# A change to a kernel

A Trainium2 kernel in raw Bass. Each change is traced through the code before it is run; then its result is given, and at the end why.

## The inputs

The reference program's inputs, by name, type and shape:

~~~text
x: float32 [2, 1024, 256]
cond_256: float32 [2, 64]
mask_SxS_bk1: bool [1024, 1024]
L0_cond_rms_w: float32 [256]
L0_cond_wg_W: float32 [256, 8]
L0_cond_wg_b: float32 [8]
L0_cond_gg_W: float32 [64, 8]
L0_cond_gg_b: float32 [8]
L0_cond_W1: float32 [8, 256, 512]
L0_cond_b1: float32 [8, 512]
L0_cond_W2: float32 [8, 512, 512]
L0_cond_b2: float32 [8, 512]
L0_cond_W3: float32 [8, 512, 256]
L0_cond_b3: float32 [8, 256]
L0_attn_Wqkv: float32 [256, 768]
L0_attn_bqkv: float32 [768]
L0_attn_Wg: float32 [256, 682]
L0_attn_bg: float32 [682]
L0_attn_Wu: float32 [256, 682]
L0_attn_bu: float32 [682]
L0_attn_Wd: float32 [682, 256]
L0_attn_bd: float32 [256]
L0_attn_g1: float32 [256]
L0_attn_b1: float32 [256]
L0_attn_g2: float32 [256]
L0_attn_b2: float32 [256]
L0_cond2_Wq: float32 [256, 256]
L0_cond2_Wk: float32 [256, 256]
L0_cond2_Wv: float32 [256, 256]
L0_cond2_Wo: float32 [256, 256]
L0_cond2_rms_scale: float32 [256]
L0_cond2_Wc: float32 [512, 64]
L0_cond2_bc: float32 [512]
L0_ffn_gate_w: float32 [16, 256]
L0_ffn_w_gate: float32 [16, 256, 128]
L0_ffn_w_up: float32 [16, 256, 128]
L0_ffn_w_down: float32 [16, 128, 256]
L0_ffn_sw_gate: float32 [256, 128]
L0_ffn_sw_up: float32 [256, 128]
L0_ffn_sw_down: float32 [128, 256]
~~~

## The kernel

This version passes the check below. Parts that the changes do not touch are left out, as marked.

~~~python
import math
from contextlib import ExitStack
import concourse.bass as bass
from concourse import mybir
ALU = mybir.AluOpType
ACT = mybir.ActivationFunctionType
F32 = mybir.dt.float32
F32R = mybir.dt.float32r
BF16 = mybir.dt.bfloat16
I32 = mybir.dt.int32
U32 = mybir.dt.uint32
U8 = mybir.dt.uint8
AX = mybir.AxisListType
P = 128
GT = 512
# ... lines 16 to 24 left out
    def link(self, ins):
        self.k += 1
        ins.then_inc(self.sem, 1)
        self.eng.wait_ge(self.sem, self.base + self.k)
def adaln_block(nc, d, out):
    T, D = d["x"].shape
    B = d["cond"].shape[0]
    S = T // B
    C = d["cond"].shape[1]
    NT, KC, G = T // P, D // P, T // GT
    TG = GT // P
# ... lines 36 to 38 left out
    F = d["Wg"].shape[1]
    FC = -(-F // P)
    FR = F - (FC - 1) * P
# ... lines 42 to 46 left out
    QT = S // P
    KB = 32
    NKB = S // KB
    with ExitStack() as ctx:
# ... lines 51 to 66 left out
        dve_chain = Chain(None, sem("dve_chain"))
# ... lines 68 to 78 left out
        def stage_experts1(held, la_raw, la_in, la_w, la_split, la_rows, la_rin, spare, la_head):
# ... lines 80 to 88 left out
            names = ("whi", "x0in", "xin", "xset", "xturned", "xhi", "xsplit", "hps", "evac", "hhi", "hsplit", "hdve",
                     "ops", "oadd", "stored", "zeroed")
# ... lines 91 to 111 left out
            with ExitStack() as st:
# ... lines 113 to 335 left out
                def _(act):
# ... lines 337 to 342 left out
                    def logits_out(g):
                        act.wait_ge(flat, g + 1)
                        act.activation(lgT[:, g * GT:(g + 1) * GT], ps[(0, 2, 5, 6)[g]][0:E1, :], ACT.Copy).then_inc(flat_out, 1)
# ... lines 346 to 360 left out
                    def weights_hi(par, c, loads):
                        o, o_end, n = CHUNKS[c]
                        act.wait_ge(win[n], 16 * loads)
                        act.activation(half_of(par, 0, c), raw[:, o:o_end], ACT.Copy).then_inc(whi, 1)
# ... lines 365 to 378 left out
                    def rows_hi(n):
                        act.wait_ge(xturned, n + 1)
                        act.activation(xs[0][:, :, :], ps[5][:, :].rearrange("p (k t) -> p k t", k=KC),
                                       ACT.Copy).then_inc(xhi, 1)
# ... lines 383 to 475 left out
                def _(dve):
# ... lines 477 to 530 left out
                    ch.link(dve.tensor_reduce(nt[:, :], over[:, :, :], AX.X, ALU.add))
                    ch.link(dve.scalar_tensor_tensor(out=tri8[:, :, :], in0=nt[:, :].unsqueeze(1).to_broadcast([P, E1, E1]), scalar=1.0,
                                                     in1=tri8[:, :, :], op0=ALU.max, op1=ALU.mult))
                    ch.link(dve.tensor_reduce(bt[:, :], tri8[:, :, :], AX.X, ALU.add))
# ... lines 535 to 539 left out
                    ch.link(dve.tensor_reduce(pf[:, :, :], ohr[:, :, :, :], AX.X, ALU.add))
# ... lines 541 to 588 left out
                    ch.link(dve.tensor_reduce(sm[:, :], top[:, :, :], AX.X, ALU.add))
# ... lines 590 to 653 left out
        def ff_up(pe, w, s, done):
            g, m = s // FC, s % FC
# ... lines 656 to 670 left out
        def query_high(act, q_hi, u, ready, done, before=0):
            m, g = query_of(u)
            act.wait_ge(ready, before + u + 1)
            act.activation(q_hi[:, m, g * GT:(g + 1) * GT].bitcast(F32R), query_bank(u), ACT.Copy).then_inc(done, 1)
        def query_low(dve, q_hi, q_lo, u, ready, done, before=0):
# ... lines 676 to 679 left out
        def stage_linear_attention(qp, ff_raw, ff_in, ff_w, ff_b, ff_head, la_rin, w, wsp, bkv, gb, second, la_head):
# ... lines 681 to 692 left out
            with ExitStack() as st:
# ... lines 694 to 731 left out
                def _(sp):
# ... lines 733 to 738 left out
                    for v, s_ in zip(ff_b, ("bg", "bu")):
                        sp.dma_start(v[:, 0:FC - 1], d[s_ + "_cols"]).then_inc(ff_bin, 16)
                        sp.dma_start(v[0:FR, FC - 1:FC], d[s_][(FC - 1) * P:F].rearrange("(p a) -> p a", a=1),
# ... lines 742 to 839 left out
                def _(act):
                    def halves(g):
                        act.wait_ge(gathered[g], 16 * 2)
                        for i in range(g * TG, (g + 1) * TG):
                            act.activation(y[:, i, :], y[:, i, :], ACT.Copy, scale=top2[:, i, 0:1]).then_inc(half, 1)
                    def hi(n):
                        k, sl = split_at(n)
                        act.wait_ge(turned, n0 + n + 1)
                        act.activation(act_hi[:, k, sl], turned_bank(n), ACT.Copy).then_inc(hi_done, 1)
# ... lines 849 to 856 left out
                    def query_hi(n):
                        m, sl = split_at(n)
                        act.wait_ge(qsum, n + 1)
                        act.activation(qp[0][:, m, sl], qr_sb[:, n % 2, :], ACT.Copy).then_inc(qhi, 1)
                    def keys(i):
# ... lines 862 to 864 left out
                        act.activation(kt_s[i % KT][0][:, D:2 * D], ps[3 + i % 2][:, D:2 * D], ACT.Copy).then_inc(vhi, 1)
# ... lines 866 to 870 left out
                    def sums_out(b):
                        act.wait_ge(kvps, (b + 1) * NB)
                        for c in range(KC):
                            if b:
                                act.wait_ge(kvdone, (b - 1) * KC + c + 1)
                            act.activation(kv32[:, c, :], ps[5 + c][:, 0:LW], ACT.Copy).then_inc(kvout, 1)
# ... lines 877 to 879 left out
                    for n in range(2):
                        act.wait_ge(ff_in[n], 16)
                        act.activation(ff_w[n][0][:, :, 0:F], ff_raw[n][:, :, :], ACT.Copy).then_inc(ff_hi, 1)
# ... lines 883 to 910 left out
                def _(pool):
# ... lines 912 to 918 left out
                    for n in range(2):
                        pool.memset(ff_b[n][:, FC - 1:FC], 0.0).then_inc(ones, 1)
                    pool.memset(minus[:, :], -1.0).then_inc(ones, 1)
                    for n in range(2):
                        for half_ in range(2):
                            pool.memset(ff_w[n][half_][:, :, F:FC * P].bitcast(F32), 0.0)
# ... lines 925 to 1071 left out
        def stage_feed_forward(qp, raw, mask_rows, mask_home, w, b_, ff_head, pj_raw, pj_in, xk, gb, free, wq, qsplit, qps, q_hi, qhi, rawd, at):
# ... lines 1073 to 1076 left out
            sil, h32d, hhi, hsp = (sem(f"ff_{x}") for x in ("silu", "h32", "hhi", "hsplit"))
            ops, used, rreq, root, normed = (sem(f"ff_{x}") for x in ("ops", "used", "rreq", "root", "normed"))
# ... lines 1079 to 1084 left out
            with ExitStack() as st:
                def sbl(name, shape, dt=F32):
                    return st.enter_context(nc.sbuf_tensor(name, shape, dt))
                wd = [sbl(f"ff_wd{h}", [P, FC, D], F32R) for h in "hl"]
                sl_sb, h32 = sbl("ff_silusb", [P, 2, GT]), sbl("ff_h32sb", [P, 2, GT])
                HS = KC * T // GT
                hh = [v[:, :, :].rearrange("p k t -> p (k t)").rearrange("p (m t) -> p m t", t=GT) for v in qp]
# ... lines 1092 to 1096 left out
                NS = G * FC
                COUNTED = {g * FC + m: (g - 1) * 4 + n for g in (1, 2) for n, m in enumerate((0, 2, 3, 5))}
                assert len(COUNTED) == QT
                L1 = G - 1
                def low_part(eng, s):
                    eng.wait_ge(hhi, s + 1)
                    eng.tensor_tensor(hh[1][:, s % HS, :], h32[:, s % 2, :], hh[0][:, s % HS, :], ALU.subtract).then_inc(hsp, 1)
                @block.sync
                def _(sp):
                    sp.wait_ge(padded, 1)
                    sp.dma_start(rawd[:, 0:FC - 1, :],
                                 d["Wd"][0:(FC - 1) * P].rearrange("(c p) n -> p c n", p=P)).then_inc(d_in, 16)
                    sp.dma_start(rawd[0:FR, FC - 1, :], d["Wd"][(FC - 1) * P:F]).then_inc(d_in, 16)
# ... lines 1110 to 1115 left out
                    for n, rows_of in enumerate(mask_rows):
                        sp.dma_start(mask_home(n).bitcast(I32),
                                     d["mask"].rearrange("(q p) t -> p q t", p=P)[:, rows_of, :]).then_inc(mask_in[n], 16)
                @block.tensor
                def _(pe):
                    def up(s):
                        if s > 2:
                            pe.wait_ge(h32d, s - 1 if s > 3 else 1)
                        ff_up(pe, w, s, hps)
                    def down(g):
                        if g == 0:
                            pe.wait_ge(wsp, 1)
                        pe.wait_ge(hsp, (g + 1) * FC)
                        for j in range(TG):
                            i = g * TG + j
                            if i >= 2:
                                pe.wait_ge(used, i - 1)
                            for n, (m, (a, b)) in enumerate((m, p) for m in range(FC) for p in PASSES):
                                last = pe.matmul(ps[4 + i % 2][:, 0:D], hh[a][:, (g * FC + m) % HS, j * P:(j + 1) * P],
                                                 wd[b][:, m, :], start=n == 0, stop=n == 3 * FC - 1)
                            last.then_inc(ops, 1)
                            if g == L1 - 1 and j == 0:
                                count_keys()
                            if g == L1 and j == 1:
                                turn(g - 1)
                    def count_keys():
                        pe.wait_ge(at_ones, 1)
                        pe.wait_ge(seen, 1)
                        pe.wait_ge(lo_done, n0 + KC)
                        pe.matmul(ps[7][:, 0:NKB], at.one[:, :], at.keys[:, :], start=True, stop=True).then_inc(counts_ps, 1)
                    def turn(g):
                        if g == L1 - 1:
                            pe.wait_ge(joined, 1)
                        else:
                            pe.wait_ge(normed, g + 1)
                        if g == 1:
                            pe.wait_ge(seen, 2)
                        for k in range(KC):
                            if g:
                                pe.wait_ge(lo_done, n0 + (g - 1) * KC + k + 1)
                            for j in range(TG):
                                last = pe.transpose(ps[6 + k % 2][:, j * P:(j + 1) * P],
                                                    y[:, g * TG + j, k * P:(k + 1) * P], ident[:, :])
                            last.then_inc(turned, 1)
                    def turn_last(j):
                        if j < TG - 1:
                            pe.wait_ge(joined, j + 2)
                        else:
                            pe.wait_ge(normed, L1)
                        for k in range(KC):
                            last = pe.transpose(ps[6 + k % 2][:, j * P:(j + 1) * P],
                                                y[:, L1 * TG + j, k * P:(k + 1) * P], ident[:, :])
                            if j == TG - 1:
                                last.then_inc(turned, 1)
                    for g in range(G):
                        for m in range(2, FC):
                            up(g * FC + m)
                        if g + 1 < G:
                            for m in range(2):
                                up((g + 1) * FC + m)
                            down(g)
                            if g:
                                turn(g - 1)
                    pe.wait_ge(qsplit, 2)
                    for u in range(KC):
                        pe.wait_ge(h32d, NS - 1 + u)
                        query_product(pe, wq, u, qps)
                    down(L1)
                    for u in range(KC, 2 * KC):
                        query_product(pe, wq, u, qps)
                    pe.wait_ge(lo_done, n0 + L1 * KC)
                    for j in range(TG):
                        turn_last(j)
                @block.scalar
                def _(act):
                    def hi(g):
                        sl = slice(g * GT, (g + 1) * GT)
                        for k in range(KC):
                            act.wait_ge(turned, n0 + g * KC + k + 1)
                            act.activation(act_hi[:, k, sl], ps[6 + k % 2], ACT.Copy).then_inc(hi_done, 1)
                    def take_root(g):
                        sl = slice(g * TG, (g + 1) * TG)
                        act.wait_ge(rreq, g + 1)
                        act.activation(rstd[:, sl], rstd[:, sl], ACT.Sqrt).then_inc(root, 1)
                    act.wait_ge(bin_, 16 * 4)
                    for s in range(NS):
                        g, m = s // FC, s % FC
                        act.wait_ge(hps, 2 * s + 1)
                        if s >= 2:
# ... lines 1205 to 1210 stand in the diff
                            norm_group(act, y, g - 1, rstd, shift, shifted, scaled)
                        if g >= 2 and m == 1:
                            hi(g - 2)
                        if g == 1 and m == FC - 1:
                            act.wait_ge(pj_in, 48)
                            act.activation(wq[0][:, :, :], pj_raw[:, 0, :, :], ACT.Copy).then_inc(qsplit, 1)
                        if g == L1 and m == 2:
                            act.activation(at.identb[:, :], ident[:, :], ACT.Copy).then_inc(at.ready, 1)
                    for u in range(KC):
                        query_high(act, q_hi, u, qps, qhi)
                    act.wait_ge(hps, 2 * NS)
                    for n, home in enumerate((at.wk, at.wv)):
                        act.activation(home[0], pj_raw[:, n + 1, :, :], ACT.Copy).then_inc(at.weights, 1)
                    for i in range(L1 * TG, NT):
                        if i == NT - 1:
                            query_high(act, q_hi, KC, qps, qhi)
                        act.wait_ge(rreq, L1 + i - L1 * TG + 1)
                        act.activation(rstd[:, i:i + 1], rstd[:, i:i + 1], ACT.Sqrt).then_inc(root, 1)
                        if i == L1 * TG + 1:
                            hi(L1 - 1)
                        if i < NT - 1:
                            act.wait_ge(inverted, i - L1 * TG + 1)
                            act.activation(y[:, i, :], y[:, i, :], ACT.Copy, scale=rstd[:, i:i + 1]).then_inc(spread, 1)
                    act.activation(at.idle[:, :], ident[:, 0:1], ACT.Exp)
                    hi(L1)
                    query_high(act, q_hi, KC + 1, qps, qhi)
                @block.gpsimd
                def _(pool):
                    def constants():
                        pool.memset(at.one[:, :], 1.0).then_inc(at_ones, 1)
                        pool.iota(at.rank[:, :], pattern=[[1, NKB]], base=0, channel_multiplier=0,
                                  allow_small_or_imprecise_dtypes=True).then_inc(at_ones, 1)
                        owns = ((at.own8, HC, HD), (at.own4, HB, KB))
                        for own, heads, size in owns:
                            pool.memset(own[:, :], 1.0).then_inc(at_ones, 1)
                        pool.wait_ge(at_ones, 4)
                        for own, heads, size in owns:
                            pool.affine_select(out=own[:, :], in_=own[:, :], compare_op=ALU.is_ge, fill=0.0,
                                               base=0, pattern=[[-size, heads]], channel_multiplier=1).then_inc(at_ones, 1)
                        pool.wait_ge(at_ones, 6)
                        for own, heads, size in owns:
                            pool.affine_select(out=own[:, :], in_=own[:, :], compare_op=ALU.is_ge, fill=0.0,
                                               base=size - 1, pattern=[[size, heads]], channel_multiplier=-1).then_inc(at_ones, 1)
                        pool.memset(at.mx[:, :, :], 3.0 * MASKED).then_inc(at_ones, 1)
                        pool.wait_ge(at_ones, 8)
                        for b in range(B):
                            pool.tensor_tensor(at.vb[:, b, :, :, HD], at.own4[:, :].unsqueeze(1).to_broadcast([P, 4, HB]),
                                               at.one[:, 0:4 * HB].rearrange("p (n h) -> p n h", n=4), ALU.mult).then_inc(at.ready, 1)
                    pool.memset(rawd[:, FC - 1, :], 0.0).then_inc(padded, 1)
                    for s in range(NS):
                        g, m = s // FC, s % FC
                        if s < NS - 2:
                            low_part(pool, s)
                        if g == 2 and m == 0:
                            pool.wait_ge(qsplit, 1)
                            pool.tensor_tensor(wq[1][:, :, :], pj_raw[:, 0, :, :], wq[0][:, :, :], ALU.subtract).then_inc(qsplit, 1)
                        if g == 1 and m == 2:
                            constants()
                        if m % 2 and s < 4 * G:
                            r = s // 2 // 2
                            sl = slice(r * TG, (r + 1) * TG)
                            if s // 2 % 2 == 0:
                                pool.wait_ge(gin, 48)
                                pool.tensor_tensor(y[:, sl, :], y[:, sl, :], group_rows(gb[:, 2, :]), ALU.add).then_inc(biased, 1)
                            else:
                                pool.wait_ge(xin[r], 16)
                                pool.tensor_tensor(xk[:, sl, :], xk[:, sl, :], group_rows(gb[:, 1, :]), ALU.add).then_inc(xbiased, 1)
                    sl = slice((L1 - 1) * TG, L1 * TG)
                    pool.wait_ge(scaled, L1)
                    pool.tensor_tensor(y[:, sl, :], y[:, sl, :], group_rows(gb[:, 0, :]), ALU.mult).then_inc(gained, 1)
                    pool.wait_ge(gained, 1)
                    pool.wait_ge(xbiased, L1)
                    pool.tensor_tensor(y[:, sl, :], y[:, sl, :], xk[:, sl, :], ALU.add).then_inc(joined, 1)
                    for n, home in enumerate((at.wk, at.wv)):
                        pool.wait_ge(at.weights, n + 1)
                        pool.tensor_tensor(home[1], pj_raw[:, n + 1, :, :], home[0], ALU.subtract).then_inc(at.wsp, 1)
                    pool.wait_ge(xbiased, G)
                    for j in range(TG - 1):
                        i = L1 * TG + j
                        pool.wait_ge(spread, j + 1)
                        pool.tensor_tensor(y[:, i, :], y[:, i, :], xk[:, i, :], ALU.add).then_inc(joined, 1)
                @block.vector
                def _(dve):
                    ch = dve_chain.on(dve)
                    def hidden(s):
                        m = s % FC
                        dve.wait_ge(sil, s + 1)
                        dve.wait_ge(hps, 2 * s + 2)
                        if s >= 2:
                            dve.wait_ge(hsp, s if s == NS - 1 else s - 1)
# ... lines 1301 to 1310 stand in the diff
                        sl = slice(g * GT, (g + 1) * GT)
                        for k in range(KC):
                            dve.wait_ge(hi_done, n0 + g * KC + k + 1)
                            dve.tensor_tensor(act_lo[:, k, sl], ps[6 + k % 2], act_hi[:, k, sl],
                                              ALU.subtract).then_inc(lo_done, 1)
                    def add(g):
                        dve.wait_ge(biased, g + 1)
                        for i in range(g * TG, (g + 1) * TG):
                            dve.wait_ge(ops, i + 1)
                            dve.tensor_tensor(y[:, i, :], ps[4 + i % 2][:, 0:D], y[:, i, :], ALU.add).then_inc(used, 1)
                            if g == L1 - 1 and i % TG < TG - 1:
                                (live_count, live_order, live_list)[i % TG]()
                        for i in range(g * TG, (g + 1) * TG):
                            dve.wait_ge(used, i + 1)
                            last = dve.bn_stats(stats[:, i, :], y[:, i, :])
                        ch.link(last)
                        for i in range(g * TG, (g + 1) * TG):
                            last = dve.bn_aggr(mv[:, i, :], stats[:, i, :])
                        ch.link(last)
                        sl = slice(g * TG, (g + 1) * TG)
                        norm_root(ch, rreq, mv[:, sl, 1], rstd[:, sl], 1e-5)
                    def count(q):
                        n = 0 if q < mask_rows[0].stop else 1
                        dve.wait_ge(mask_in[n], 16)
                        dve.tensor_reduce(free[:, q, :], mask_home(n)[:, q - mask_rows[n].start, :].bitcast(U8)
                                          .rearrange("p (j t) -> p j t", t=KB), AX.X, ALU.add)
                    def norm(g):
                        shift_group(ch, g, mv, rstd, shift, root, shifted)
                    def gain(g):
                        dve.wait_ge(scaled, g + 1)
                        dve.wait_ge(xbiased, g + 1)
                        gain_group(ch, y, g, gb[:, 0, :], xk[:, g * TG:(g + 1) * TG, :]).then_inc(normed, 1)
                    def add_last(j):
                        i = L1 * TG + j
                        dve.wait_ge(ops, i + 1)
                        dve.tensor_tensor(y[:, i, :], ps[4 + i % 2][:, 0:D], y[:, i, :], ALU.add).then_inc(used, 1)
                        dve.wait_ge(used, i + 1)
                        ch.link(dve.bn_stats(stats[:, i, :], y[:, i, :]))
                        ch.link(dve.bn_aggr(mv[:, i, :], stats[:, i, :]))
                        norm_root(ch, rreq, mv[:, i:i + 1, 1], rstd[:, i:i + 1], 1e-5)
                    def norm_last(j):
                        i = L1 * TG + j
                        ch.link(dve.scalar_tensor_tensor(out=y[:, i, :], in0=y[:, i, :], scalar=mv[:, i, 0:1], in1=gb[:, 0, :],
                                                         op0=ALU.subtract, op1=ALU.mult))
                        dve.wait_ge(root, L1 + j + 1)
                        if j < TG - 1:
                            dve.reciprocal(rstd[:, i:i + 1], rstd[:, i:i + 1]).then_inc(inverted, 1)
                            return
                        ch.link(dve.reciprocal(rstd[:, i:i + 1], rstd[:, i:i + 1]))
                        dve.scalar_tensor_tensor(out=y[:, i, :], in0=y[:, i, :], scalar=rstd[:, i:i + 1], in1=xk[:, i, :],
                                                 op0=ALU.mult, op1=ALU.add).then_inc(normed, 1)
                    def free_keys():
                        ch.link(dve.tensor_scalar(free[:, :, :], free[:, :, :], -1.0, float(KB), ALU.mult, ALU.add))
                        dve.tensor_reduce(at.keys[:, :], free[:, :, :].rearrange("p q j -> p j q"), AX.X, ALU.add).then_inc(seen, 1)
                        ch.link(dve.tensor_reduce(at.cnt[:, :], free[:, :, :], AX.X, ALU.add))
                        ch.link(dve.reciprocal(at.pen[:, :], at.cnt[:, :]))
                        dve.tensor_scalar(at.pen[:, :], at.pen[:, :], 0.0, None, ALU.mult).then_inc(at.penned, 1)
                    def live_count():
                        dve.wait_ge(counts_ps, 1)
                        dve.wait_ge(at_ones, 2)
                        dve.tensor_scalar(at.lv[:, :], ps[7][:, 0:NKB], 0.0, None, ALU.is_gt).then_inc(seen, 1)
                        dve.wait_ge(seen, 2)
                        ch.link(dve.tensor_reduce(at.nl[:, :], at.lv[:, :], AX.X, ALU.add))
                        ch.link(dve.tensor_scalar(at.nl[:, :], at.nl[:, :], 1.0, None, ALU.max))
                        ch.link(dve.tensor_copy(at.n_live[:, :], at.nl[:, :]))
                        ch.link(dve.tensor_scalar(at.rb[:, :], at.lv[:, :], 1000.0, -900.0, ALU.mult, ALU.add))
                        ch.link(dve.tensor_tensor(at.rb[:, :], at.rb[:, :], at.rank[:, :], ALU.subtract))
                    def live_order():
                        for n in range(NKB // 8):
                            eight = slice(n * 8, (n + 1) * 8)
                            ch.link(dve.max(at.srt[:, eight], at.rb[:, :]))
                            if n + 1 < NKB // 8:
                                ch.link(dve.match_replace(out=at.rb[:, :], in_to_replace=at.srt[:, eight], in_values=at.rb[:, :], imm_value=-5000.0))
                    def live_list():
                        ch.link(dve.tensor_scalar(at.srt[:, :], at.srt[:, :], -1.0, 100.0, ALU.mult, ALU.add))
                        ch.link(dve.tensor_scalar(at.rb[:, :], at.srt[:, :], float(NKB), None, ALU.is_lt))
                        ch.link(dve.tensor_tensor(at.srt[:, :], at.srt[:, :], at.rb[:, :], ALU.mult))
                        dve.tensor_copy(at.live_at[:, :], at.srt[:, :]).then_inc(at.counted, 1)
                    for s in range(NS):
                        g, m = s // FC, s % FC
                        hidden(s)
                        if g == L1 and m == 0:
                            free_keys()
                        if s == 2:
                            dve.wait_ge(d_in, 32)
                            weights_split(dve, ch, [(rawd[:, :, :], wd[0][:, :, :], wd[1][:, :, :])], wsp)
                        if g and m == 1:
                            add(g - 1)
                            if g >= 2:
                                lo(g - 2)
                        if g and m == 2:
                            norm(g - 1)
                        if g in range(1, L1) and m == 4:
                            gain(g - 1)
                        if s in COUNTED:
                            count(COUNTED[s])
                    dve.wait_ge(biased, G)
                    dve.wait_ge(xbiased, G)
                    for u in range(KC):
                        query_low(dve, q_hi, at.q_lo, u, qhi, at.qlo)
                    for j in range(TG):
                        add_last(j)
                        norm_last(j)
                        if j == 1:
                            lo(L1 - 1)
                    query_low(dve, q_hi, at.q_lo, KC, qhi, at.qlo)
                    lo(L1)
        OU, OD, NW2 = KC * H2, 2 * KC * H2, 2 * KC * H2 + D
        def load_expert2(sp, raw, win, e, slot):
# ... lines 1420 to 1423 left out
        def stage_attention(q_hi, homes, mask_rows, mask_home, v_tok, wq, qps, qhi, at, load_ahead, pre, loaded, e2_raw, e2_in):
# ... lines 1425 to 1434 left out
            names = ("sil", "csb", "mod", "wsp", "ops", "copied", "sq", "rreq", "root", "normed", "sq2",
                     "rturned", "rhi", "rlo", "gsq", "groot", "gnormed", "gps", "gsp", "lps", "zin", "zout", "root2", "flat", "flatout")
            (sil, csb, modp, owsp, ops, copied, sq, rreq, root, normed, sq2,
             rturned, rhi, rlo, gsq, groot, gnormed, gps, gsp, lps, zin, zout, root2, lflat, flat_out) = (sem(f"cd_{x}") for x in names)
            names = ("dve", "hps", "sil", "h32", "hhi", "hsp", "ops", "used", "out")
            dch, hps, esil, h32d, hhi, hsp, eops, used, stored = (sem(f"e2_{x}") for x in names)
            LAG = 2
            SP_ = 2 * G
            HS = 4
# ... lines 1444 to 1448 left out
            with ExitStack() as st:
# ... lines 1450 to 1454 left out
                kt = [sbl(f"at_kt{h}", [P, KC * B, KB], F32R) for h in "hl"]
                mb = sbl("at_mb", [P, QT, KB], BF16)
# ... lines 1457 to 1472 left out
                hh = [v.rearrange("p (m t) -> p m t", t=GT) for v in
                      (q_hi[:, :, :].rearrange("p k t -> p (k t)")[:, h * HS * GT:(h + 1) * HS * GT] for h in range(2))]
# ... lines 1475 to 1477 left out
                sl_sb, h32 = take(2, GT), take(2, GT)
# ... lines 1479 to 1521 left out
                def _(pe):
                    def project_keys(j):
                        pe.wait_ge(xhi, j + 1)
                        pe.wait_ge(xlo, j + 1)
                        for c in range(KC):
                            for i, (k, (w_, x_)) in enumerate((k, p) for k in range(KC) for p in PASSES):
                                last = pe.matmul(ps[7][:, c * B * KB:(c + 1) * B * KB], wk[w_][:, k, c * P:(c + 1) * P],
# ... lines 1529 to 1535 left out
                    def scores(j, i):
# ... lines 1537 to 1541 left out
                        pe.matmul(bank, identb[:, :], mb[:, u, :].unsqueeze(1).to_broadcast([P, NH, KB]), start=True, stop=False)
# ... lines 1543 to 1545 left out
                        for a, h in ((0, 0), (1, 0), (0, 1)):
                            for c in range(KC):
                                last = pe.matmul(bank[:, c * HC * KB:(c + 1) * HC * KB], (q_hi, q_lo)[a][:, c, i * P:(i + 1) * P],
# ... lines 1549 to 1597 left out
                    def turn(g, first_bank, done, free, n):
                        if first_bank == 0:
                            pe.wait_ge(rows_set, n_blocks * NI + g * TG)
                        for k in range(KC):
                            if g:
                                pe.wait_ge(free, n + (g - 1) * KC + k + 1)
# ... lines 1604 to 1607 left out
                    def product(g):
                        pe.wait_ge(lo_done, n0 + (g + 1) * KC)
                        for i in tiles_of(g):
# ... lines 1611 to 1615 left out
                            last.then_inc(ops, 1)
# ... lines 1617 to 1637 left out
                    def up(s, step, e):
# ... lines 1639 to 1641 left out
                        for v, (o, bank) in enumerate(((0, ps[s % 2]), (OU, ps[2 + s % 2]))):
                            pe.wait_ge((esil, h32d)[v], step + 1)
# ... lines 1644 to 1677 left out
                    def down(s, step):
                        par = (s // G) % 2
                        pe.wait_ge(hsp, step + 1)
                        for j in range(TG):
                            pe.wait_ge(used, step * TG + j + 1)
                            for n, (a, b) in enumerate(PASSES):
                                last = pe.matmul(ps[4 + j][:, 0:D], hh[a][:, s % HS, j * P:(j + 1) * P],
# ... lines 1685 to 1698 left out
                def _(act):
                    act.nop().then_inc(ptc, 2)
                    def block_hi(j):
                        jt = block_at(act, j)
                        act.activation(xt[0], act_hi[:, :, :].rearrange("p k (b s) -> p (k b) s", b=B)
                                       [:, :, bass.ds(jt * KB, KB)].unsqueeze(2).to_broadcast([P, KC * B, 4, KB]), ACT.Copy).then_inc(xhi, 1)
                    def mask_block(j):
                        jt = block_at(act, j)
                        for part, rows_of in enumerate(mask_rows):
                            last = act.activation(mb[:, rows_of, :], mask_home(part).bitcast(U8)[:, :, bass.ds(jt * KB, KB)],
                                                  ACT.Copy, scale=MASKED)
                        last.then_inc(mb_set, 1)
                    def keys_hi(j):
                        act.wait_ge(kps, j + 1)
                        act.activation(kt[0][:, :, :].rearrange("p n t -> p (n t)"), ps[7][:, 0:KC * B * KB], ACT.Copy).then_inc(khi, 1)
# ... lines 1714 to 1719 left out
                    def weights_out(j, i):
# ... lines 1721 to 1723 left out
                        act.activation(pT[:, i % 2, :], ps[3 + i % 2], ACT.Copy).then_inc(ptc, 1)
# ... lines 1725 to 1741 left out
                    def hi(g, banks, wait, done, n):
                        sl = slice(g * GT, (g + 1) * GT)
                        for k in range(KC):
                            act.wait_ge(wait, n + g * KC + k + 1)
                            act.activation(act_hi[:, k, sl], ps[banks + k % 2], ACT.Copy).then_inc(done, 1)
                    def logits_out(g):
                        act.wait_ge(lflat, g + 1)
                        act.activation(lgT[:, g * GT:(g + 1) * GT], ps[7][0:E2, :], ACT.Copy).then_inc(flat_out, 1)
                    def squares(g, ready, per, sums, done):
                        for i in tiles_of(g):
                            if per and i % TG == TG // 2 and g + 1 < G:
                                hi(g + 1, 0, turned, hi_done, n0)
                            if per and i % 2 == 0:
                                for j in (i, i + 1):
                                    act.wait_ge(ops, j + 1)
                                    act.activation(xc[:, j, :], ps[2 + j % 2][:, 0:D], ACT.Copy).then_inc(copied, 1)
# ... lines 1758 to 1786 left out
                    def body(s, step, *_):
# ... lines 1788 to 1790 left out
                        act.wait_ge(h32d, step + 1)
# ... lines 1792 to 1794 left out
                def _(pool):
# ... lines 1796 to 1832 left out
                    def body(s, step, *_):
                        if s is None:
                            return
                        pool.wait_ge(hhi, step + 1)
                        pool.tensor_tensor(hh[1][:, s % HS, :], h32[:, s % 2, :], hh[0][:, s % HS, :],
# ... lines 1838 to 1840 left out
                def _(dve):
# ... lines 1842 to 1846 left out
                    def block_lo(j):
                        jt = block_at(dve, j)
                        dve.tensor_copy(xt[1], act_lo[:, :, :].rearrange("p k (b s) -> p (k b) s", b=B)
                                        [:, :, bass.ds(jt * KB, KB)].unsqueeze(2).to_broadcast([P, KC * B, 4, KB])).then_inc(xlo, 1)
                    def keys_lo(j):
                        dve.wait_ge(khi, j + 1)
                        dve.tensor_tensor(kt[1][:, :, :].rearrange("p n t -> p (n t)"), ps[7][:, 0:KC * B * KB],
                                          kt[0][:, :, :].rearrange("p n t -> p (n t)"), ALU.subtract).then_inc(klo, 1)
                    def spread_keys(j, b):
                        dve.wait_ge(klo, j + 1)
                        for h in range(2):
                            last = dve.tensor_tensor(ks[h].rearrange("p (c b) h t -> p b c h t", b=B)[:, b],
                                                     kt[h][:, :, :].rearrange("p (c b) t -> p b c t", b=B)[:, b].unsqueeze(2).to_broadcast([P, KC, HC, KB]),
                                                     own8[:, :].unsqueeze(1).unsqueeze(3).to_broadcast([P, KC, HC, KB]), ALU.mult)
# ... lines 1861 to 1865 left out
                    def maximum(j, i):
                        dve.wait_ge(sps, j * NI + i + 1)
                        dve.tensor_reduce(mn[:, i, :], ps[i % 3].rearrange("p (h t) -> p h t", t=KB), AX.X, ALU.max).then_inc(red, 1)
# ... lines 1869 to 1871 left out
                    def shift(j, i):
# ... lines 1873 to 1875 left out
                        dve.tensor_tensor(z[:, i % 3, :].rearrange("p (h t) -> p h t", t=KB), ps[i % 3].rearrange("p (h t) -> p h t", t=KB),
                                          mn[:, i, :].unsqueeze(2).to_broadcast([P, NH, KB]), ALU.subtract).then_inc(zed, 1)
# ... lines 1878 to 1928 left out
                    def hidden(s, step, later):
# ... lines 1930 to 1933 left out
                        dve.tensor_tensor(h32[:, s % 2, :], ps[2 + s % 2][:, :], sl_sb[:, s % 2, :],
                                          ALU.mult).then_inc(h32d, 1)
                        dve.wait_ge(h32d, step + 3)
                        dve.tensor_copy(hh[0][:, s % HS, :], h32[:, s % 2, :]).then_inc(hhi, 1)
                    dve.nop().then_inc(h32d, 2)
# ... lines 1939 to 1990 left out
                    ch.link(dve.tensor_reduce(sm[:, :], top[:, :, :], AX.X, ALU.add))
# ... lines 1992 to 2032 left out
        free = sb("at_free", [P, QT, NKB])
        ff_raw = [sb(f"ff_raw{n}", [P, KC, F]) for n in range(2)]
        mask_rows = (slice(0, QT // 2 + 1), slice(QT // 2 + 1, QT))
        def mask_home(n):
            words = (mask_rows[n].stop - mask_rows[n].start) * (S // 4)
            return ff_raw[n][:, :, :].rearrange("p k n -> p (k n)")[:, 0:words].rearrange("p (q t) -> p q t", t=S // 4)
# ... lines 2039 to 2041 left out
        ff_home = sb("ff_w", [P, 4, KC, FC * P], F32R)
        ff_w = [[ff_home[:, 2 * n + h, :, :] for h in range(2)] for n in range(2)]
        ff_b = [sb(f"ff_b{n}", [P, FC]) for n in "gu"]
# ... lines 2045 to 2048 left out
        rawd = sb("ff_rawd", [P, FC, D])
# ... lines 2050 to 2052 left out
        kept, mid = KC * B * HC * KB, KC * T
        at_homes = (ff_raw[0][:, :, :].rearrange("p k n -> p (k n)"), ff_raw[1][:, :, :].rearrange("p k n -> p (k n)"), rawd_line)
        class at:
# ... lines 2056 to 2064 left out
            ks = [qp_line[:, n * kept:(n + 1) * kept].rearrange("p (n h t) -> p n h t", h=HC, t=KB) for n in range(2)]
            xt = [qp_line[:, 2 * kept + n * GT:2 * kept + (n + 1) * GT].rearrange("p (n r t) -> p n r t", r=4, t=KB) for n in range(2)]
# ... lines 2067 to 2071 left out
        stage_feed_forward(qp, ff_raw, mask_rows, mask_home, ff_w, ff_b, ff_head, pj_raw, pj_in, v_tok, rows, free, wq, qsplit, qps, kT_hi, qhi, rawd, at)
# ... lines 2073 to 2086 left out
        stage_attention(kT_hi, at_homes, mask_rows, mask_home, v_tok, wq, qps, qhi, at, load_ahead, pre, pre_in, e2_raw, e2_in)
# ... lines 2088 to 2125 left out
~~~

## The check

Each version is built for the chip and then run in the instruction-level simulator with its race detector on. The run must end, and the outputs must be finite and agree with the reference within bounds. A version can fail by a data race, a semaphore race, a deadlock, NaN or inf, wrong values, a read of memory that it has not written, or a refusal by the build. The simulator fills memory that was never written with NaN and refuses most reads of bytes that still belong to an earlier tile.

## Change 1, to the kernel above

~~~diff
--- before.py
+++ after.py
@@ -1205,6 +1205,10 @@
                             act.wait_ge(h32d, s - 1)
                         act.activation(sl_sb[:, s % 2, :], ff_banks(s)[0], ACT.Silu,
                                        bias=bg[:, m:m + 1]).then_inc(sil, 1)
+                        act.wait_ge(h32d, s + 1)
+                        if s >= HS:
+                            act.wait_ge(ops, ((s - HS) // FC + 1) * TG)
+                        act.activation(hh[0][:, s % HS, :], h32[:, s % 2, :], ACT.Copy).then_inc(hhi, 1)
                         if g and m == 2:
                             take_root(g - 1)
                         if g and m == 3:
@@ -1301,10 +1305,6 @@
                         dve.scalar_tensor_tensor(out=h32[:, s % 2, :], in0=ff_banks(s)[1],
                                                  scalar=bu[:, m:m + 1], in1=sl_sb[:, s % 2, :],
                                                  op0=ALU.add, op1=ALU.mult).then_inc(h32d, 1)
-                        dve.wait_ge(h32d, s + 1)
-                        if s >= HS:
-                            dve.wait_ge(ops, ((s - HS) // FC + 1) * TG)
-                        dve.tensor_copy(hh[0][:, s % HS, :], h32[:, s % 2, :]).then_inc(hhi, 1)
                         if s >= NS - 2:
                             low_part(dve, s)
                     def lo(g):
~~~

### Trace

1. Hunk 1 (ACT loop, after the Silu): adds a wait on `h32d` for s+1, a wait on `ops` when s >= HS, and an ACT Copy from `h32[:, s % 2, :]` to `hh[0][:, s % HS, :]` that increments `hhi`. Hunk 2 (DVE `hidden`): removes the same two waits and the `tensor_copy` that incremented `hhi`. No buffer, bank or shape changes.

2. Sizes. `(0, 2, 5, 6)[g]` gives G=4. PSUM slices up to 2*D fit D=256, so KC=2, and HS=8. The assert on COUNTED gives QT=8. The offsets (0, 2, 3, 5), beside work at m=1 and m=4, fit FC=6. NS is then 24 and L1=3.

3. Is the new copy legal? ACT reads and writes SBUF, fp32 to F32R, as `query_hi` does into `qp[0]`. Its input is ordered by `h32d >= s+1`, so that closes.

4. Can h32 or hh be overwritten early? For s=2, `hidden` waits `hsp >= 1`; pool's `low_part(0)` waited `hhi >= 1`, raised by ACT's copy 0. For s=23, `hsp >= 23` covers low parts 0 to 22. For hh at s=8, ACT waits `ops >= 4`, so down(0) has finished; at s=14 it is 8, and at s=20 it is 12. hh[1] inherits that through `hhi`. On DVE, `low_part(dve, 22)` reads h32 after `hhi >= 23`, which implies `h32d >= 23`. All ordered.

5. Does the lockstep close a cycle? ACT at s now needs DVE's iteration s-1 to finish. At s=8 (g=1, m=2), DVE must finish add(0), which needs down(0), which needs `hsp >= 6`, all from earlier trips. `norm(0)` needs root from `take_root(0)`, after ACT's copy 8, which needs only `hidden(8)`. `gain(0)` at m=4 needs scaled from ACT's m=3. At s=19, ACT's `hi(1)` needs turn(1) after down(2); DVE's add(2) runs after `hidden(19)` and does not need `hi(1)`, while `lo(1)` follows it. At s=22 DVE waits `hhi >= 23`; ACT's Silu 22 needs `hps >= 45` and `h32d >= 21`, and its copy 22 needs `h32d >= 23` and `ops >= 12`. No cycle.

6. Is a semaphore met by mixed increments? `hhi` now has one source, ACT, in trip order. `hsp` still comes from pool for 0 to 21 and DVE for 22 and 23; the final waits, 23 and 24, need every prior increment. Nothing new.

7. What else did DVE's removed `dve.wait_ge(h32d, s + 1)` order? It made DVE wait for an increment of its own that came after all its earlier instructions. One instruction without an increment is `count(q)`: `dve.tensor_reduce(free[:, q, :], ...)`, neither linked nor counted. Its reader is `free_keys`, on the same engine: `dve.tensor_scalar(free[:, :, :], free[:, :, :], -1.0, ...)`.

8. COUNTED with g=2, m=5 is s=17, q=7. DVE order is `hidden(17)`, `count(7)`, `hidden(18)`, then `free_keys()` since g == L1 and m == 0. Before, `hidden(18)` waited on `h32d >= 19`; that increment belongs to an instruction after count(7). After the change no such wait remains.

9. Could the remaining waits in `hidden(18)` cover it? `sil >= 19` comes from Silu 18; ACT has seen at most `h32d >= 18`, from `hidden(17)`, issued before count(7). `hps >= 38` comes from up(18), which waited `h32d >= 17`. `hsp >= 17` means low part 16. None follows count(7). The `h32` product itself is issued with no DVE wait after it, and the first `ch.link` in `free_keys` waits only after the reading `tensor_scalar`.

10. Does queue order suffice? The Trainium skill's VectorE page says the DRAIN does not make a same-engine read-after-write safe without a semaphore. It also says one intervening DVE op removed the measured staleness, and here the h32 product intervenes, so silicon values might survive. The check, however, looks for ordering, and this kernel puts a wait before each same-engine dependent read: `used` before `bn_stats`, `seen` before reading `at.lv`. Earlier counts, such as q=6 at s=15, are covered because `hidden(16)`'s h32d increment follows them and Silu 18 waited `h32d >= 17`.

11. Weighing: the hi/lo transfer and the lockstep hold. The fault met first should be free[:, 7, :], written by `count(7)` and read and rewritten by `free_keys` with nothing ordering the two, on every schedule if FC=6. A pass would require the detector to accept the intervening instruction, or a larger FC. The forecast is a data race on `at_free`.

Verdict before the run: it fails with a data race (chance of passing: 13 in 100).

### Result

The version failed with a data race.

~~~text
RaceCondition: Single-core race (core 0)
READ(at_free) without proper synchronization with prior op WRITE(at_free) which is DVE instruction #626, but this READ is only synchronized with DVE instructions through #625.
Prior Instruction I-6926 : DVE TensorReduce wait:S[ff_mask1]>=16 out=[dt.float32@at_free_set+224:[[256, 128], [1, 32]]] in=[dt.uint8@ff_raw1_set+2048:[[5456, 128], [32, 32], [1, 32]]] op=AluOpType.add axis=AxisListType.X 
Current Instruction I-6931 : DVE TensorScalarPtr out=[dt.float32@at_free_set:[[256, 128], [1, 256]]] in=[dt.float32@at_free_set:[[256, 128], [1, 256]], -1, 32] op0=AluOpType.mult reverse0=False op1=AluOpType.add reverse1=False apply_transpose=False is_tensor_scalar_addr=False is_scalar_tensor_tensor=False is_tensor_tensor_scan=False negate_second_output=False  update:S[dve_chain]++1
~~~

## Trying a fix

Steps 7 to 9 found it. The WRITE, at_free_set+224 with 32 counts, is `count(7)`, DVE instruction #626 and I-6926; the READ, I-6931, is the first `tensor_scalar` of `free_keys`, ordered only through #625. A repair must put a wait on a DVE increment issued after #626 before that read.

~~~diff
--- before.py
+++ after.py
@@ -1361,4 +1361,5 @@
                                                  op0=ALU.mult, op1=ALU.add).then_inc(normed, 1)
                     def free_keys():
+                        dve.wait_ge(h32d, L1 * FC + 1)
                         ch.link(dve.tensor_scalar(free[:, :, :], free[:, :, :], -1.0, float(KB), ALU.mult, ALU.add))
                         dve.tensor_reduce(at.keys[:, :], free[:, :, :].rearrange("p q j -> p j q"), AX.X, ALU.add).then_inc(seen, 1)
~~~

With L1=3 and FC=6 the wait is for 19, the increment of `hidden(18)`, issued after `count(7)` and before `free_keys`. It restores the old ordering at the one reader and keeps the copy on ACT. It cannot deadlock, since that product is already issued. The other printed unlinked DVE results have waits of their own. The risk is a later race in left-out helpers such as `shift_group`, or a changed accuracy or handover that the first fault hid. Chance of passing: 86 in 100.

The patched version passed the check.

The run confirms that a wait for `h32d` 19 before the first read of `free` gives the order the check wants; the patched version was not run on a chip. It cures the fault and keeps the copy on ACT. "must put a wait on a DVE increment issued after #626": the reduce's own increment, linked in `count`, would also do. "have waits of their own": earlier `bn_stats` rely on the last one's link.

## Why change 1 failed

The rule, from the message and the Trainium skill's VectorE page: DVE queue order does not protect a same-engine read-after-write. What covers a write that has no increment is a wait on an increment of a later compute instruction of the same engine, or an explicit drain. In the passing kernel that was `dve.wait_ge(h32d, s + 1)` in `hidden(18)`. The page also says one intervening DVE op removed the staleness it measured, and the h32 product intervenes, so a chip would likely be unharmed. This pair on a chip: not run.

The trace in hindsight. Steps 7 to 9 decided it, and they hold. Step 2 rested on guesses for D and FC. The message agrees with them: a row of 5456 bytes is KC × F × 4, which with KC=2 makes F=682 and FC=6, and 256 elements of `at_free` are 8 × 32. The condition "if FC=6" in step 11 is therefore met. Step 10's doubt is settled for the checker: an intervening instruction does not satisfy it. The patched version keeps the transfer to ACT and passes, so steps 4 to 6 are borne out in the simulator.

To carry over. When a wait is taken off an engine such as VectorE, alone or with the operation that it served, list every earlier write of that engine without an increment of its own, and check that a wait still covers it before its next reader, on the same engine too.
